# Sparse attention reworked: softmax weights transposed through the Vector engine and a DRAM round trip, key selection interleaved with head groups, and the layernorm path choice

A Trainium2 kernel in Tile, reviewed for correctness before it was run.

## The reference

~~~python
import numpy as np
import jax
import jax.numpy as jnp
def _softmax(x, axis=-1):
    return jax.nn.softmax(x, axis=axis)
def _gelu(x):
    return jax.nn.gelu(x, approximate=True)
def _silu(x):
    return jax.nn.silu(x)
def _sigmoid(x):
    return jax.nn.sigmoid(x)
def _layernorm(x, axis=-1, eps=1e-05):
    m = jnp.mean(x, axis=axis, keepdims=True)
    v = jnp.var(x, axis=axis, keepdims=True)
    return (x - m) / jnp.sqrt(v + eps)
def _scatter_add(tgt, idx, src, axis=0):
    return tgt.at[idx].add(src)
def _segment_sum(src, seg, n):
    return jax.ops.segment_sum(src, seg, n)
kernel_name = 'mk_macaron_d1_jaxref_r8_3e8491'
def setup_inputs(seed: int=0):
    np.random.seed(seed)
    _w = jnp.asarray
    def _L0_attn_setup():
        import jax, jax.numpy as jnp
        import numpy as np
        TOPK = 32
        NEG = -1e+30
        def hadamard(x):
            d = x.shape[-1]
            shape = x.shape
            x = x.reshape(-1, d)
            h = 1
            while h < d:
                x = x.reshape(-1, d // (2 * h), 2, h)
                a, b = (x[:, :, 0, :], x[:, :, 1, :])
                x = jnp.stack([a + b, a - b], axis=2).reshape(-1, d)
                h *= 2
            return (x * d ** (-0.5)).reshape(shape)
        key = jax.random.key(seed)
        ks = jax.random.split(key, 8)
        D, S, B = (256, 256, 1)
        Hi, Di, H, hd = (16, 128, 16, 128)
        w = 0.02
        return {'x': jax.random.normal(ks[0], (B, S, D), jnp.float32), 'wq_idx': jax.random.normal(ks[1], (D, Hi * Di), jnp.float32) * w, 'wk_idx': jax.random.normal(ks[2], (D, Di), jnp.float32) * w, 'w_iw': jax.random.normal(ks[3], (D, Hi), jnp.float32) * w, 'wq': jax.random.normal(ks[4], (D, H * hd), jnp.float32) * w, 'wk': jax.random.normal(ks[5], (D, hd), jnp.float32) * w, 'wv': jax.random.normal(ks[6], (D, hd), jnp.float32) * w, 'wo': jax.random.normal(ks[7], (H * hd, D), jnp.float32) * w}
    _L0_attn_in = _L0_attn_setup()
    def _L0_ffn_setup():
        import jax, jax.numpy as jnp
        import numpy as np
        B, S, D = (4, 64, 256)
        E, K, H = (8, 2, 176)
        HS = 2 * 176
        ALPHA = 0.001
        W_SCALE = 0.02
        def _moe_forward(hidden_states, gate_w, w_gate, w_up, w_down, sw_gate, sw_up, sw_down):
            b, s, d = hidden_states.shape
            x = hidden_states.reshape(-1, d)
            T = x.shape[0]
            logits = x @ gate_w
            scores = jax.nn.softmax(logits, axis=-1)
            topk_w, topk_idx = jax.lax.top_k(scores, K)
            mask = jax.nn.one_hot(topk_idx, E, dtype=scores.dtype).sum(axis=1)
            ce = mask.mean(axis=0)
            Pi = scores.mean(axis=0)
            aux_loss = (Pi * ce * E).sum() * ALPHA
            comb = jnp.zeros((T, E), dtype=x.dtype)
            comb = comb.at[jnp.arange(T)[:, None], topk_idx].add(topk_w)
            g = jax.nn.silu(jnp.einsum('td,edh->teh', x, w_gate)) * jnp.einsum('td,edh->teh', x, w_up)
            routed = jnp.einsum('teh,ehd,te->td', g, w_down, comb)
            shared = jax.nn.silu(x @ sw_gate) * (x @ sw_up) @ sw_down
            out = (routed + shared).reshape(b, s, d)
            return (out, aux_loss)
        key = jax.random.key(seed)
        ks = jax.random.split(key, 8)
        rn = lambda k, sh: jax.random.normal(k, sh, dtype=jnp.float32)
        return {'hidden_states': rn(ks[0], (B, S, D)), 'gate_w': rn(ks[1], (D, E)) * W_SCALE, 'w_gate': rn(ks[2], (E, D, H)) * W_SCALE, 'w_up': rn(ks[3], (E, D, H)) * W_SCALE, 'w_down': rn(ks[4], (E, H, D)) * W_SCALE, 'sw_gate': rn(ks[5], (D, HS)) * W_SCALE, 'sw_up': rn(ks[6], (D, HS)) * W_SCALE, 'sw_down': rn(ks[7], (HS, D)) * W_SCALE}
    _L0_ffn_in = _L0_ffn_setup()
    _d = {'L0_attn_x': _L0_attn_in['x'], 'L0_attn_wq_idx': _L0_attn_in['wq_idx'], 'L0_attn_wk_idx': _L0_attn_in['wk_idx'], 'L0_attn_w_iw': _L0_attn_in['w_iw'], 'L0_attn_wq': _L0_attn_in['wq'], 'L0_attn_wk': _L0_attn_in['wk'], 'L0_attn_wv': _L0_attn_in['wv'], 'L0_attn_wo': _L0_attn_in['wo'], 'L0_ffn_gate_w': _L0_ffn_in['gate_w'], 'L0_ffn_w_gate': _L0_ffn_in['w_gate'], 'L0_ffn_w_up': _L0_ffn_in['w_up'], 'L0_ffn_w_down': _L0_ffn_in['w_down'], 'L0_ffn_sw_gate': _L0_ffn_in['sw_gate'], 'L0_ffn_sw_up': _L0_ffn_in['sw_up'], 'L0_ffn_sw_down': _L0_ffn_in['sw_down']}
    _x0 = _d['L0_attn_x']
    _d['L0_attn_x'] = jax.random.normal(jax.random.fold_in(jax.random.key(seed), 1), (8, 256, 256), dtype=_x0.dtype)
    del _x0
    return _d
def reference(L0_attn_x, L0_attn_wq_idx, L0_attn_wk_idx, L0_attn_w_iw, L0_attn_wq, L0_attn_wk, L0_attn_wv, L0_attn_wo, L0_ffn_gate_w, L0_ffn_w_gate, L0_ffn_w_up, L0_ffn_w_down, L0_ffn_sw_gate, L0_ffn_sw_up, L0_ffn_sw_down):
    def _L0_attn_ref(x, wq_idx, wk_idx, w_iw, wq, wk, wv, wo):
        import jax, jax.numpy as jnp
        import numpy as np
        TOPK = 32
        NEG = -1e+30
        def hadamard(x):
            d = x.shape[-1]
            shape = x.shape
            x = x.reshape(-1, d)
            h = 1
            while h < d:
                x = x.reshape(-1, d // (2 * h), 2, h)
                a, b = (x[:, :, 0, :], x[:, :, 1, :])
                x = jnp.stack([a + b, a - b], axis=2).reshape(-1, d)
                h *= 2
            return (x * d ** (-0.5)).reshape(shape)
        B, S, D = x.shape
        Di = wk_idx.shape[-1]
        Hi = w_iw.shape[-1]
        hd = wk.shape[-1]
        H = wq.shape[-1] // hd
        qi = hadamard((x @ wq_idx).reshape(B, S, Hi, Di))
        ki = hadamard(x @ wk_idx)
        iw = x @ w_iw
        logits = jax.nn.relu(jnp.einsum('bthd,bsd->bhts', qi, ki))
        I = jnp.einsum('bth,bhts->bts', iw, logits)
        t = jnp.arange(S)
        causal = t[None, :, None] >= t[None, None, :]
        I = jnp.where(causal, I, NEG)
        vals, idx = jax.lax.top_k(I, TOPK)
        valid = vals > NEG / 2
        q = (x @ wq).reshape(B, S, H, hd)
        k = x @ wk
        v = x @ wv
        gather = jax.vmap(lambda kk, ii: kk[ii])
        k_sel, v_sel = (gather(k, idx), gather(v, idx))
        scores = jnp.einsum('bthd,btkd->bhtk', q, k_sel) * hd ** (-0.5)
        scores = jnp.where(valid[:, None], scores, NEG)
        p = jax.nn.softmax(scores, axis=-1)
        o = jnp.einsum('bhtk,btkd->bthd', p, v_sel)
        return o.reshape(B, S, H * hd) @ wo
    def _L0_ffn_ref(hidden_states, gate_w, w_gate, w_up, w_down, sw_gate, sw_up, sw_down):
        import jax, jax.numpy as jnp
        import numpy as np
        B, S, D = (4, 64, 256)
        E, K, H = (8, 2, 176)
        HS = 2 * 176
        ALPHA = 0.001
        W_SCALE = 0.02
        def _moe_forward(hidden_states, gate_w, w_gate, w_up, w_down, sw_gate, sw_up, sw_down):
            b, s, d = hidden_states.shape
            x = hidden_states.reshape(-1, d)
            T = x.shape[0]
            logits = x @ gate_w
            scores = jax.nn.softmax(logits, axis=-1)
            topk_w, topk_idx = jax.lax.top_k(scores, K)
            mask = jax.nn.one_hot(topk_idx, E, dtype=scores.dtype).sum(axis=1)
            ce = mask.mean(axis=0)
            Pi = scores.mean(axis=0)
            aux_loss = (Pi * ce * E).sum() * ALPHA
            comb = jnp.zeros((T, E), dtype=x.dtype)
            comb = comb.at[jnp.arange(T)[:, None], topk_idx].add(topk_w)
            g = jax.nn.silu(jnp.einsum('td,edh->teh', x, w_gate)) * jnp.einsum('td,edh->teh', x, w_up)
            routed = jnp.einsum('teh,ehd,te->td', g, w_down, comb)
            shared = jax.nn.silu(x @ sw_gate) * (x @ sw_up) @ sw_down
            out = (routed + shared).reshape(b, s, d)
            return (out, aux_loss)
        out, _aux = _moe_forward(hidden_states, gate_w, w_gate, w_up, w_down, sw_gate, sw_up, sw_down)
        return out
    x = L0_attn_x
    x = x + 0.5 * _L0_ffn_ref(_layernorm(x, axis=-1), L0_ffn_gate_w, L0_ffn_w_gate, L0_ffn_w_up, L0_ffn_w_down, L0_ffn_sw_gate, L0_ffn_sw_up, L0_ffn_sw_down)
    x = x + _L0_attn_ref(_layernorm(x, axis=-1), L0_attn_wq_idx, L0_attn_wk_idx, L0_attn_w_iw, L0_attn_wq, L0_attn_wk, L0_attn_wv, L0_attn_wo)
    x = x + 0.5 * _L0_ffn_ref(_layernorm(x, axis=-1), L0_ffn_gate_w, L0_ffn_w_gate, L0_ffn_w_up, L0_ffn_w_down, L0_ffn_sw_gate, L0_ffn_sw_up, L0_ffn_sw_down)
    return x
_drawn_inputs = setup_inputs
def setup_inputs(seed=0):
    import zlib
    import numpy as np
    out = dict(_drawn_inputs(seed))
    spreads = {}
    factors = {'L0_attn_wq': 8.0,
     'L0_attn_wk': 8.0,
     'L0_ffn_gate_w': 8.0,
     'L0_ffn_w_gate': 8.0,
     'L0_ffn_w_up': 8.0,
     'L0_ffn_w_down': 8.0,
     'L0_ffn_sw_gate': 2.748,
     'L0_ffn_sw_up': 2.726,
     'L0_ffn_sw_down': 2.718}
    for name, (base, spread) in spreads.items():
        noise = np.random.default_rng([zlib.crc32(name.encode()), seed]).standard_normal(out[name].shape)
        drawn = base * np.exp(spread * noise) if base else spread * noise
        out[name] = jnp.asarray(drawn.astype(out[name].dtype))
    for name, factor in factors.items():
        out[name] = (out[name] * factor).astype(out[name].dtype)
    return out
~~~

## The kernel before

This version passed the check below.

~~~python
from contextlib import ExitStack
import concourse.bass as bass
import concourse.tile as tile
from concourse import mybir
from concourse.masks import make_identity
from concourse._compat import with_exitstack
F32 = mybir.dt.float32
BF16 = mybir.dt.bfloat16
I32 = mybir.dt.int32
AF = mybir.ActivationFunctionType
ALU = mybir.AluOpType
AX = mybir.AxisListType
P = 128
TOPK = 32
NEG = -1e30
TAKEN = -3e38
EPS = 1e-5
@with_exitstack
def macaron_kernel(
    ctx: ExitStack,
    tc: tile.TileContext,
    x_in: bass.AP,
    wq_idx: bass.AP,
    wk_idx: bass.AP,
    w_iw: bass.AP,
    wq: bass.AP,
    wk: bass.AP,
    wv: bass.AP,
    wo: bass.AP,
    gate_w: bass.AP,
    w_gate: bass.AP,
    w_up: bass.AP,
    w_down: bass.AP,
    sw_gate: bass.AP,
    sw_up: bass.AP,
    sw_down: bass.AP,
    out: bass.AP,
):
    nc = tc.nc
    B, S, D = x_in.shape
    NT = B * S // P
    KD = D // P
    TPB = S // P
    HI = w_iw.shape[1]
    HD = wk.shape[1]
    H = wq.shape[1] // HD
    assert HI == H and wk_idx.shape[1] == HD == P and TPB == 2 and KD == 2
    E, _, HE = w_gate.shape
    HS = sw_gate.shape[1]
    K = 2
    assert E == 8 and HS == 2 * HE and HE % 2 == 0
    HH = HE // 2
    NSC = (HS + P - 1) // P
    NB = (NT * P * K) // P + E - 1
    EW = 2 * KD * HE + 2 * D
    HG = 4
    HW = 8
    SCALE = HD ** -0.5
    xr = x_in.rearrange("b s d -> (b s) d").rearrange("(n p) d -> p n d", p=P)
    outr = out.rearrange("b s d -> (b s) d").rearrange("(n p) d -> p n d", p=P)
    const = ctx.enter_context(tc.tile_pool(name="const", bufs=1))
    wts = ctx.enter_context(tc.tile_pool(name="wts", bufs=1))
    res = ctx.enter_context(tc.tile_pool(name="res", bufs=1))
    small = ctx.enter_context(tc.tile_pool(name="small", bufs=3))
    psum = ctx.enter_context(tc.tile_pool(name="psum", bufs=2, space=bass.MemoryType.PSUM))
    dram = ctx.enter_context(tc.tile_pool(name="dram", bufs=1, space=bass.MemoryType.DRAM))
    x = res.tile([P, NT, D], F32, name="x")
    xnT = res.tile([P, KD, NT * P], F32, name="xnT")
    wsg_sb = wts.tile([P, KD, HS + E], F32, name="wsg_sb")
    wsu_sb = wts.tile([P, KD, HS], F32, name="wsu_sb")
    wsd_sb = wts.tile([P, NSC, D], F32, name="wsd_sb")
    wall = wts.tile([P, E, EW], F32, name="wall")
    wi_sb = wts.tile([P, KD, HI + 1, HD], F32, name="wi_sb")
    wq_sb = wts.tile([P, KD, H * HD], F32, name="wq_sb")
    wk_sb = wts.tile([P, KD, HD], F32, name="wk_sb")
    wv_sb = wts.tile([P, KD, HD + HI], F32, name="wv_sb")
    starts = [0, 2, 4, 8, 12, NT]
    groups = [range(a, b) for a, b in zip(starts, starts[1:])]
    for g in groups:
        nc.sync.dma_start(out=x[:, g.start : g.stop, :], in_=xr[:, g.start : g.stop, :])
    nc.scalar.dma_start(out=wsg_sb[:, :, 0:HS], in_=sw_gate.rearrange("(k p) h -> p k h", p=P))
    nc.scalar.dma_start(out=wsg_sb[:, :, HS:], in_=gate_w.rearrange("(k p) e -> p k e", p=P))
    nc.sync.dma_start(out=wsu_sb, in_=sw_up.rearrange("(k p) h -> p k h", p=P))
    nfull = HS // P
    nc.sync.dma_start(
        out=wsd_sb[:, 0:nfull, :],
        in_=sw_down[0 : nfull * P, :].rearrange("(c p) d -> p c d", p=P),
    )
    tail = HS - nfull * P
    if tail:
        nc.sync.dma_start(out=wsd_sb[0:tail, nfull, :], in_=sw_down[nfull * P : HS, :])
    expert_loads, attn_loads = [], []
    def later(loads, out, in_, queue=nc.sync):
        loads.append(lambda: queue.dma_start(out=out, in_=in_))
    for k in range(KD):
        for j, w in ((0, w_gate), (1, w_up)):
            c0 = (2 * k + j) * HE
            later(
                expert_loads,
                wall[:, :, c0 : c0 + HE],
                w[:, k * P : (k + 1) * P, :].rearrange("e p h -> p e h"),
            )
    for c in range(2):
        c0 = 2 * KD * HE + c * D
        later(
            expert_loads,
            wall[0:HH, :, c0 : c0 + D],
            w_down[:, c * HH : (c + 1) * HH, :].rearrange("e h d -> h e d"),
        )
    later(attn_loads, wi_sb[:, :, HI, :], wk_idx.rearrange("(k p) d -> p k d", p=P))
    later(attn_loads, wk_sb, wk.rearrange("(k p) d -> p k d", p=P))
    later(attn_loads, wv_sb[:, :, 0:HD], wv.rearrange("(k p) d -> p k d", p=P))
    later(attn_loads, wv_sb[:, :, HD:], w_iw.rearrange("(k p) h -> p k h", p=P))
    HL = 4
    for h0 in range(0, HI, HL):
        for k in range(KD):
            later(
                attn_loads,
                wi_sb[:, k, h0 : h0 + HL, :],
                wq_idx[k * P : (k + 1) * P, h0 * HD : (h0 + HL) * HD].rearrange(
                    "p (h d) -> p h d", d=HD
                ),
            )
    for h0 in range(0, H, HL):
        for k in range(KD):
            cols = slice(h0 * HD, (h0 + HL) * HD)
            later(attn_loads, wq_sb[:, k, cols], wq[k * P : (k + 1) * P, cols])
    ident = const.tile([P, P], F32, name="ident")
    make_identity(nc, ident)
    cap = const.tile([P, P], F32, name="cap")
    cbias = const.tile([P, P], F32, name="cbias")
    for t, val in ((cap, 3e38), (cbias, 0.0)):
        nc.gpsimd.memset(t, val)
        nc.gpsimd.affine_select(
            out=t,
            in_=t,
            compare_op=ALU.is_ge,
            fill=NEG,
            base=0,
            pattern=[[-1, P]],
            channel_multiplier=1,
        )
    before = const.tile([P, P], BF16, name="before")
    nc.gpsimd.memset(before, 1.0)
    nc.gpsimd.affine_select(
        out=before,
        in_=before,
        compare_op=ALU.is_gt,
        fill=0.0,
        base=0,
        pattern=[[1, P]],
        channel_multiplier=-1,
    )
    ones = const.tile([P, P], BF16, name="ones")
    nc.gpsimd.memset(ones, 1.0)
    def counted(name, pattern, base=0, channel=0, dtype=F32, pool=const):
        t = pool.tile([P] + [n for _, n in pattern], dtype, name=name, bufs=1)
        nc.gpsimd.iota(
            t, pattern, base=base, channel_multiplier=channel,
            allow_small_or_imprecise_dtypes=True,
        )
        return t
    expert8 = counted("expert8", [[0, NT], [1, E]], base=-E)
    steps = counted("steps", [[0, E], [P, NT]])
    NA = 4
    row = counted("row", [[0, 1]], channel=1)
    tile_of = counted("tile_of", [[1, NT], [NT, K]], base=NT, dtype=BF16)
    spare = counted("spare", [[P, NB]], base=(K + 1) * NT * P, channel=1)
    magic = const.tile([P, 1], F32, name="magic")
    nc.gpsimd.memset(magic, float(0x5F3759DF))
    inner = const.tile([P, E, NT], F32, name="inner")
    nc.gpsimd.memset(inner, 1.0)
    nc.gpsimd.memset(inner[:, :, 0:1], 0.0)
    def layernorm(tiles, xn_dram=None):
        g0, n = tiles[0], len(tiles)
        mv = small.tile([P, n, 2], F32, tag="mv", name=f"mv_{g0}")
        for j, i in enumerate(tiles):
            st = small.tile([P, 6], F32, tag="st", name=f"st_{i}")
            nc.vector.bn_stats(st, x[:, i, :])
            nc.vector.bn_aggr(mv[:, j, :], st)
        ve = small.tile([P, n], F32, tag="ve", name=f"ve_{g0}")
        nc.vector.tensor_scalar(ve, mv[:, :, 1], EPS, None, ALU.add)
        rstd = small.tile([P, n], F32, tag="rstd", name=f"rstd_{g0}")
        if xn_dram is not None:
            sd = small.tile([P, n], F32, tag="sd", name=f"sd_{g0}")
            nc.scalar.activation(sd, ve, AF.Sqrt)
            nc.vector.reciprocal(rstd, sd)
        else:
            half = small.tile([P, n], I32, tag="half", name=f"half_{g0}")
            nc.vector.tensor_scalar(half, ve.bitcast(I32), 1, None, ALU.arith_shift_right)
            guess = small.tile([P, n], I32, tag="guess", name=f"guess_{g0}")
            nc.vector.tensor_tensor(
                guess, magic.to_broadcast([P, n]), half, ALU.subtract
            )
            y = guess.bitcast(F32)
            for it in range(3):
                sq = small.tile([P, n], F32, tag="sq", name=f"sq_{g0}_{it}")
                nc.vector.tensor_tensor(sq, y, y, ALU.mult)
                nc.vector.scalar_tensor_tensor(sq, sq, -0.5, ve, ALU.mult, ALU.mult)
                z = rstd
                if it < 2:
                    z = small.tile([P, n], F32, tag="z", name=f"z_{g0}_{it}")
                nc.vector.scalar_tensor_tensor(z, sq, 1.5, y, ALU.add, ALU.mult)
                y = z
        for j, i in enumerate(tiles):
            xn = small.tile([P, D], F32, tag="xn", name=f"xn_{i}", bufs=5)
            nc.vector.tensor_scalar(
                xn, x[:, i, :], mv[:, j, 0:1], rstd[:, j : j + 1], ALU.subtract, ALU.mult
            )
            if xn_dram is not None:
                nc.sync.dma_start(out=xn_dram[i * P : (i + 1) * P, :], in_=xn)
            pt = psum.tile([P, KD, P], F32, tag="C", name=f"pt_{i}")
            for k in range(KD):
                nc.tensor.transpose(pt[:, k, :], xn[:, k * P : (k + 1) * P], ident)
            nc.scalar.copy(xnT[:, :, i * P : (i + 1) * P], pt)
    def route(n, lg, place, block, pool, keep, meanwhile):
        def t(name, shape, dtype=F32):
            return pool.tile([P] + shape, dtype, tag=f"r_{name}", name=f"{name}_{n}", bufs=1)
        def wide(a, shape):
            return a.unsqueeze(len(a.shape)).to_broadcast([P] + shape)
        top = t("top", [NT, K])
        hot = t("hot", [NT, K, E])
        eq = t("eq", [NT, E])
        rest = t("rest", [NT, E])
        mx = t("mx", [NT])
        for k in range(K):
            src = lg if k == 0 else rest
            nc.vector.tensor_reduce(top[:, :, k], src, AX.X, ALU.max)
            nc.vector.tensor_tensor(eq, src, wide(top[:, :, k], [NT, E]), ALU.is_equal)
            nc.vector.tensor_tensor(eq, eq, expert8, ALU.mult)
            nc.vector.tensor_reduce(mx, eq, AX.X, ALU.min)
            nc.vector.tensor_tensor(hot[:, :, k, :], expert8, wide(mx, [NT, E]), ALU.is_equal)
            if k + 1 < K:
                nc.vector.scalar_tensor_tensor(
                    rest, hot[:, :, k, :], NEG, lg, ALU.mult, ALU.add
                )
        marks = t("marks", [NT, E], BF16)
        nc.vector.tensor_tensor(marks, hot[:, :, 0, :], hot[:, :, 1, :], ALU.add)
        pc = psum.tile([P, 2, NT, E], F32, tag="D", name=f"pc_{n}")
        nc.tensor.matmul(pc[:, 0], before, marks, start=True, stop=True)
        nc.tensor.matmul(pc[:, 1], ones, marks, start=True, stop=True)
        here = t("here", [E, NT])
        nc.vector.tensor_copy(here, pc[:, 1].rearrange("p i e -> p e i"))
        upto = t("upto", [E, NT])
        nc.vector.tensor_tensor_scan(
            upto.rearrange("p e i -> p (e i)"),
            inner.rearrange("p e i -> p (e i)"),
            here.rearrange("p e i -> p (e i)"),
            0.0,
            ALU.mult,
            ALU.add,
        )
        full = t("full", [E, NT])
        nc.vector.tensor_tensor(
            full, upto[:, :, NT - 1 : NT].to_broadcast([P, E, NT]), steps, ALU.is_gt
        )
        nblk = t("nblk", [E])
        nc.vector.tensor_reduce(nblk, full, AX.X, ALU.add)
        end = t("end", [E])
        nc.vector.tensor_tensor_scan(end, ones[:, 0:E], nblk, 0.0, ALU.mult, ALU.add)
        first = t("first", [E])
        nc.vector.tensor_tensor(first, end, nblk, ALU.subtract)
        nc.vector.tensor_tensor(upto, upto, here, ALU.subtract)
        nc.vector.scalar_tensor_tensor(
            upto, wide(first, [E, NT]), float(P), upto, ALU.mult, ALU.add
        )
        slots = t("slots", [NT, E])
        nc.vector.tensor_tensor(
            slots, pc[:, 0], upto.rearrange("p e i -> p i e"), ALU.add
        )
        nc.vector.tensor_tensor(
            hot, hot, slots.unsqueeze(2).to_broadcast([P, NT, K, E]), ALU.mult
        )
        slot = t("slot", [NT, K])
        nc.vector.tensor_reduce(slot, hot, AX.X, ALU.add)
        slot_i = t("slot_i", [NT, K], I32)
        nc.vector.tensor_copy(slot_i, slot)
        b_i = t("b_i", [NT, K], I32)
        nc.vector.tensor_scalar(b_i, slot_i, 7, None, ALU.arith_shift_right)
        b_f = t("b_f", [NT * K], BF16)
        nc.vector.tensor_copy(b_f, b_i.rearrange("p i k -> p (i k)"))
        r_f = t("r_f", [NT * K], BF16)
        nc.vector.scalar_tensor_tensor(
            r_f, b_f, -float(P), slot.rearrange("p i k -> p (i k)"), ALU.mult, ALU.add
        )
        in_block = t("in_block", [NB, NT * K], BF16)
        nc.vector.tensor_tensor(
            in_block, block, b_f.unsqueeze(1).to_broadcast([P, NB, NT * K]), ALU.is_equal
        )
        parts = t("parts", [2, NB, NT * K], BF16)
        nc.vector.tensor_scalar(parts[:, 0], in_block, row, None, ALU.mult)
        nc.vector.tensor_tensor(
            parts[:, 1],
            in_block,
            tile_of.rearrange("p i k -> p (i k)").unsqueeze(1).to_broadcast([P, NB, NT * K]),
            ALU.mult,
        )
        ats = []
        for j0 in range(0, NT * K, NA * K):
            at = pool.tile([P, P, NA * K], BF16, tag="r_at", name=f"at_{n}_{j0}", bufs=NT // NA)
            ats.append(at)
            nc.vector.tensor_tensor(
                at,
                place,
                r_f[:, j0 : j0 + NA * K].unsqueeze(1).to_broadcast([P, P, NA * K]),
                ALU.is_equal,
            )
        meanwhile()
        tk = psum.tile([P, 2, NB], F32, tag="D", name=f"tk_{n}")
        for j in range(NT * K):
            nc.tensor.matmul(
                tk,
                ats[j // (NA * K)][:, :, j % (NA * K)],
                parts[:, :, :, j],
                start=(j == 0),
                stop=(j == NT * K - 1),
            )
        tk_f = t("tk_f", [2, NB])
        nc.vector.tensor_copy(tk_f, tk)
        goes = t("goes", [NB])
        nc.vector.scalar_tensor_tensor(
            goes, tk_f[:, 1, :], float(P), tk_f[:, 0, :], ALU.mult, ALU.add
        )
        dest = keep.tile([P, NB], I32, name=f"dest_{n}", bufs=1)
        nc.vector.tensor_copy(dest, goes)
        token = keep.tile([P, NB], I32, name=f"token_{n}", bufs=1)
        nc.vector.tensor_scalar(token, dest, NT * P - 1, None, ALU.bitwise_and)
        empty = t("empty", [NB])
        nc.vector.tensor_scalar(empty, tk_f[:, 1, :], 0.0, None, ALU.is_equal)
        nc.vector.tensor_tensor(empty, empty, spare, ALU.mult)
        nc.vector.tensor_tensor(dest, goes, empty, ALU.add)
        past = t("past", [NB, E])
        nc.vector.tensor_tensor(
            past[0:1],
            end[0:1].unsqueeze(1).to_broadcast([1, NB, E]),
            block[0:1, :, 0:E],
            ALU.is_le,
        )
        of = t("of", [NB])
        nc.vector.tensor_reduce(of[0:1], past[0:1], AX.X, ALU.add)
        cols = keep.tile([P, NB], I32, name=f"cols_{n}", bufs=1)
        nc.vector.tensor_scalar(
            cols[0:1], of[0:1], float(E - 1), float(EW), ALU.min, ALU.mult
        )
        sc = t("sc", [NT, E])
        nc.vector.tensor_tensor(sc, lg, wide(top[:, :, 0], [NT, E]), ALU.subtract)
        nc.scalar.activation(sc, sc, AF.Exp)
        wt = small.tile([P, NT, K], F32, tag="wt", name=f"wt_{n}", bufs=1)
        nc.vector.tensor_tensor(wt, top, wide(top[:, :, 0], [NT, K]), ALU.subtract)
        nc.scalar.activation(wt, wt, AF.Exp)
        den = t("den", [NT])
        nc.vector.tensor_reduce(den, sc, AX.X, ALU.add)
        nc.vector.reciprocal(den, den)
        nc.vector.scalar_tensor_tensor(
            wt, wt, 0.5, wide(den, [NT, K]), ALU.mult, ALU.mult
        )
        return wt, token, dest, cols
    def ffn(n, pool, ahead, behind, store):
        xn_dram = dram.tile([NT * P, D], F32, name=f"xn_dram_{n}")
        y_dram = dram.tile([((K + 1) * NT + NB) * P, D], F32, name=f"y_dram_{n}")
        lg = pool.tile([P, NT, E], F32, tag="lg", name=f"lg_{n}", bufs=1)
        sg = {}
        for tiles in groups:
            layernorm(tiles, xn_dram)
            for load in expert_loads[0:2]:
                load()
            del expert_loads[0:2]
            for i in tiles:
                pg = psum.tile([P, HS + E], F32, tag="A", name=f"pg_{n}_{i}")
                for k in range(KD):
                    nc.tensor.matmul(
                        pg,
                        xnT[:, k, i * P : (i + 1) * P],
                        wsg_sb[:, k, :],
                        start=(k == 0),
                        stop=(k == KD - 1),
                    )
                nc.scalar.copy(lg[:, i, :], pg[:, HS:])
                sg[i] = pool.tile([P, HS], F32, tag=f"sg{i}", name=f"sg_{n}_{i}", bufs=1)
                nc.scalar.activation(sg[i], pg[:, 0:HS], AF.Silu)
        def shared(i):
            pu = psum.tile([P, HS], F32, tag="B", name=f"pu_{n}_{i}")
            for k in range(KD):
                nc.tensor.matmul(
                    pu,
                    xnT[:, k, i * P : (i + 1) * P],
                    wsu_sb[:, k, :],
                    start=(k == 0),
                    stop=(k == KD - 1),
                )
            gt = pool.tile([P, HS], F32, tag="gt", name=f"gt_{n}_{i}", bufs=2)
            nc.vector.tensor_tensor(gt, sg[i], pu, ALU.mult)
            pt = psum.tile([P, NSC, P], F32, tag="C", name=f"ptg_{n}_{i}")
            gT = pool.tile([P, NSC, P], F32, tag="gT", name=f"gT_{n}_{i}", bufs=2)
            for c in range(NSC):
                h = min(P, HS - c * P)
                nc.tensor.transpose(pt[0:h, c, :], gt[:, c * P : c * P + h], ident)
            nc.scalar.copy(gT[:, 0:nfull, :], pt[:, 0:nfull, :])
            if tail:
                nc.scalar.copy(gT[0:tail, nfull, :], pt[0:tail, nfull, :])
            po = psum.tile([P, D], F32, tag="D", name=f"po_{n}_{i}")
            for c in range(NSC):
                h = min(P, HS - c * P)
                nc.tensor.matmul(
                    po, gT[0:h, c, :], wsd_sb[0:h, c, :], start=(c == 0), stop=(c == NSC - 1)
                )
            nc.vector.scalar_tensor_tensor(x[:, i, :], po, 0.5, x[:, i, :], ALU.mult, ALU.add)
        def routed(b):
            xs = pool.tile([P, D], F32, tag="xs", name=f"xs_{n}_{b}", bufs=6)
            nc.gpsimd.indirect_dma_start(
                out=xs,
                out_offset=None,
                in_=xn_dram,
                in_offset=bass.IndirectOffsetOnAxis(ap=token[:, b : b + 1], axis=0),
            )
            px = psum.tile([P, KD, P], F32, tag="B", name=f"px_{n}_{b}")
            for k in range(KD):
                nc.tensor.transpose(px[:, k, :], xs[:, k * P : (k + 1) * P], ident)
            xsT = pool.tile([P, KD, P], F32, tag="xsT", name=f"xsT_{n}_{b}", bufs=3)
            nc.scalar.copy(xsT, px)
            c0 = nc.tensor.value_load(cols[0:1, b : b + 1], min_val=0, max_val=(E - 1) * EW)
            w = wall.rearrange("p e c -> p (e c)")
            pgu = psum.tile([P, 2, HE], F32, tag="A", name=f"pgu_{n}_{b}")
            for k in range(KD):
                nc.tensor.matmul(
                    pgu,
                    xsT[:, k, :],
                    w[:, bass.ds(c0 + 2 * k * HE, 2 * HE)],
                    start=(k == 0),
                    stop=(k == KD - 1),
                )
            sl = pool.tile([P, HE], F32, tag="sl", name=f"sl_{n}_{b}", bufs=3)
            nc.scalar.activation(sl, pgu[:, 0, :], AF.Silu)
            h = pool.tile([P, HE], F32, tag="h", name=f"h_{n}_{b}", bufs=3)
            scaled = nc.vector.tensor_tensor(h, sl, pgu[:, 1, :], ALU.mult)
            ph = psum.tile([HH, 2, P], F32, tag="C", name=f"ph_{n}_{b}")
            for c in range(2):
                nc.tensor.transpose(ph[:, c, :], h[:, c * HH : (c + 1) * HH], ident)
            hT = pool.tile([HH, 2, P], F32, tag="hT", name=f"hT_{n}_{b}", bufs=3)
            nc.vector.tensor_copy(hT, ph)
            py = psum.tile([P, D], F32, tag="D", name=f"py_{n}_{b}")
            for c in range(2):
                nc.tensor.matmul(
                    py,
                    hT[:, c, :],
                    w[0:HH, bass.ds(c0 + 2 * KD * HE + c * D, D)],
                    start=(c == 0),
                    stop=(c == 1),
                )
            y = pool.tile([P, D], F32, tag="y", name=f"y_{n}_{b}", bufs=4)
            nc.scalar.copy(y, py)
            stored = nc.gpsimd.indirect_dma_start(
                out=y_dram,
                out_offset=bass.IndirectOffsetOnAxis(ap=dest[:, b : b + 1], axis=0),
                in_=y,
                in_offset=None,
            ).ins
            tc.declare_no_dep(stored, group=f"y_{n}", reason="rows that differ")
            tc.add_to_no_dep_group(f"y_{n}", stored)
            if attn_loads:
                load = attn_loads.pop(0)()
                tc.add_manual_dep(
                    load.ins,
                    scaled.ins.name,
                    mybir.DependencyInfo(
                        mybir.DependencyClass.Sync, mybir.DependencyReason.DATA
                    ),
                    reason="spread over the blocks",
                )
        parts = y_dram[NT * P : (K + 1) * NT * P, :].rearrange("(k i p) d -> i p k d", k=K, p=P)
        def combine(i, pool, bufs):
            yg = pool.tile([P, K, D], F32, tag="yg", name=f"yg_{n}_{i}", bufs=bufs)
            nc.sync.dma_start(out=yg, in_=parts[i])
            for k in range(K):
                nc.vector.scalar_tensor_tensor(
                    x[:, i, :], yg[:, k, :], wt[:, i, k : k + 1], x[:, i, :], ALU.mult, ALU.add
                )
            if store:
                nc.sync.dma_start(out=outr[:, i, :], in_=x[:, i, :])
        def meanwhile():
            for i in range(0, ahead):
                shared(i)
        with tc.tile_pool(name=f"route{n}", bufs=1, reuse_waits="tile") as tables:
            place = counted(f"place_{n}", [[1, P], [0, NA * K]], dtype=BF16, pool=tables)
            block = counted(f"block_{n}", [[1, NB], [0, NT * K]], dtype=BF16, pool=tables)
            wt, token, dest, cols = route(n, lg, place, block, tables, pool, meanwhile)
        ahead += behind
        for i in range(ahead - behind, ahead):
            shared(i)
        for b in range(NB):
            routed(b)
        for i in range(ahead, NT):
            shared(i)
        return combine
    def project(b, h0, weights, name, pool, skip=0):
        dst = pool.tile([P, HG, S], F32, tag=name, name=f"{name}_{b}_{h0}", bufs=2)
        if skip:
            nc.gpsimd.memset(dst[:, :, 0:skip], 0.0)
        for hh in range(0, HG, 2):
            ps = psum.tile([P, 2, S - skip], F32, tag="A", name=f"p{name}_{b}_{h0}_{hh}")
            for j in range(2):
                for k in range(KD):
                    nc.tensor.matmul(
                        ps[:, j, :],
                        weights(k, h0 + hh + j),
                        xnT[:, k, b * S + skip : (b + 1) * S],
                        start=(k == 0),
                        stop=(k == KD - 1),
                    )
            copied = nc.scalar.copy(dst[:, hh : hh + 2, skip:], ps)
            if attn_loads:
                with tc.issue_after(copied.ins):
                    attn_loads.pop(0)()
        return dst
    def select_keys(b, pool):
        seq = slice(b * S, (b + 1) * S)
        kT = pool.tile([P, 2, S], F32, tag="kT", name=f"kT_{b}", bufs=2)
        pk = psum.tile([P, 2, S], F32, tag="A", name=f"pk_{b}")
        for j in range(2):
            for k in range(KD):
                nc.tensor.matmul(
                    pk[:, j, :],
                    wk_sb[:, k, :] if j == 0 else wi_sb[:, k, HI, :],
                    xnT[:, k, seq],
                    start=(k == 0),
                    stop=(k == KD - 1),
                )
        nc.scalar.copy(kT, pk)
        v = pool.tile([P, TPB, HD + HI], F32, tag="v", name=f"v_{b}", bufs=2)
        pv = psum.tile([P, TPB, HD + HI], F32, tag="D", name=f"pv_{b}")
        for c in range(TPB):
            for k in range(KD):
                nc.tensor.matmul(
                    pv[:, c, :],
                    xnT[:, k, b * S + c * P : b * S + (c + 1) * P],
                    wv_sb[:, k, :],
                    start=(k == 0),
                    stop=(k == KD - 1),
                )
        nc.vector.tensor_copy(v, pv)
        index = [
            pool.tile([P, (t + 1) * P], F32, tag=f"index{t}", name=f"index{t}_{b}", bufs=2)
            for t in range(TPB)
        ]
        for h0 in range(0, HI, HG):
            qi = project(b, h0, lambda k, h: wi_sb[:, k, h, :], "qi", pool, skip=TOPK)
            for t in range(TPB):
                ns = (t + 1) * P
                nh = 512 // ns
                for hh in range(0, HG, nh):
                    pl = psum.tile([P, nh, ns], F32, tag="B", name=f"pi_{b}_{h0}_{t}_{hh}")
                    for j in range(nh):
                        nc.tensor.matmul(
                            pl[:, j, :],
                            qi[:, hh + j, t * P : (t + 1) * P],
                            kT[:, 1, 0:ns],
                            start=True,
                            stop=True,
                        )
                    r = pool.tile([P, nh, ns], F32, tag="r", name=f"r_{b}_{h0}_{t}_{hh}", bufs=2)
                    nc.scalar.activation(r, pl, AF.Relu)
                    for j in range(nh):
                        h = h0 + hh + j
                        iw = v[:, t, HD + h : HD + h + 1]
                        if h == 0:
                            nc.vector.tensor_scalar(index[t], r[:, j, :], iw, None, ALU.mult)
                        else:
                            nc.vector.scalar_tensor_tensor(
                                index[t], r[:, j, :], iw, index[t], ALU.mult, ALU.add
                            )
        bias = []
        for t in range(TPB):
            ns = (t + 1) * P
            diag = slice(t * P, ns)
            cur = index[t]
            nc.vector.tensor_tensor(cur[:, diag], cur[:, diag], cap, ALU.min)
            for n in range(0, TOPK, 8):
                big = small.tile([P, 8], F32, tag="big", name=f"big_{b}_{t}_{n}")
                nc.vector.max(big, cur)
                nxt = pool.tile([P, ns], F32, tag=f"cur{t}", name=f"cur_{b}_{t}_{n}", bufs=2)
                nc.vector.match_replace(nxt, big, cur, TAKEN)
                cur = nxt
            mb = pool.tile([P, ns], F32, tag=f"mb{t}", name=f"mb_{b}_{t}", bufs=2)
            nc.vector.tensor_scalar(mb, cur, TAKEN / 2, NEG, ALU.is_gt, ALU.mult)
            nc.vector.tensor_tensor(mb[:, diag], mb[:, diag], cbias, ALU.add)
            bias.append(mb)
        return kT, v, bias
    def weigh(b, t, h0, qT, kT, bias, pool):
        ns = (t + 1) * P
        nh = 512 // ns
        ps = psum.tile([P, nh, ns], F32, tag="B", name=f"ps_{b}_{t}_{h0}")
        for j in range(nh):
            nc.tensor.matmul(
                ps[:, j, :],
                qT[:, h0 % HG + j, t * P : (t + 1) * P],
                kT[:, 0, 0:ns],
                start=True,
                stop=True,
            )
        s = pool.tile([P, nh, ns], F32, tag="s", name=f"s_{b}_{t}_{h0}", bufs=6)
        nc.vector.tensor_tensor(
            s, ps, bias[t].unsqueeze(1).to_broadcast([P, nh, ns]), ALU.add
        )
        mx = small.tile([P, nh], F32, tag="amx", name=f"amx_{b}_{t}_{h0}")
        nc.vector.tensor_reduce(mx, s, AX.X, ALU.max)
        nm = small.tile([P, nh], F32, tag="anm", name=f"anm_{b}_{t}_{h0}")
        nc.vector.tensor_scalar(nm, mx, -SCALE, None, ALU.mult)
        den = small.tile([P, nh], F32, tag="den", name=f"den_{b}_{t}_{h0}")
        p = s
        for j in range(nh):
            nc.scalar.activation(
                p[:, j, :],
                s[:, j, :],
                AF.Exp,
                bias=nm[:, j : j + 1],
                scale=SCALE,
                accum_out=den[:, j : j + 1],
            )
        rden = small.tile([P, nh], F32, tag="rden", name=f"rden_{b}_{t}_{h0}")
        nc.vector.reciprocal(rden, den)
        nc.gpsimd.tensor_tensor(
            p, p, rden.unsqueeze(2).to_broadcast([P, nh, ns]), ALU.mult
        )
        return p
    def gather_values(b, t, h0, at, p, v, oT, pool):
        nh = 512 // ((t + 1) * P)
        pt = psum.tile([P, t + 1, nh, P], F32, tag="C", name=f"pp_{b}_{t}_{h0}")
        for c in range(t + 1):
            for j in range(nh):
                nc.tensor.transpose(pt[:, c, j, :], p[:, j, c * P : (c + 1) * P], ident)
        pT = pool.tile([P, t + 1, nh, P], F32, tag="pT", name=f"pT_{b}_{t}_{h0}", bufs=2)
        nc.vector.tensor_copy(pT, pt)
        po = psum.tile([P, nh, P], F32, tag="D", name=f"pav_{b}_{t}_{h0}")
        for c in range(t + 1):
            nc.tensor.matmul(
                po, v[:, c, 0:HD], pT[:, c, :, :], start=(c == 0), stop=(c == t)
            )
        nc.scalar.copy(oT[:, at : at + nh, :], po)
        return nh
    def attend_sequence(b, kT, v, bias, pool):
        waiting = []
        oT = {}
        def finish():
            t, h0, p = waiting.pop(0)
            w0 = h0 - h0 % HW
            if (t, w0) not in oT:
                oT[t, w0] = pool.tile(
                    [P, HW, P], F32, tag=f"oT{t}", name=f"oT{t}_{b}_{w0}", bufs=1
                )
            nh = gather_values(b, t, h0, h0 - w0, p, v, oT[t, w0], pool)
            if h0 + nh < w0 + HW:
                return
            i = b * TPB + t
            po = psum.tile([P, D], F32, tag="D", name=f"pwo_{b}_{t}_{w0}")
            for h in range(HW):
                nc.tensor.matmul(
                    po,
                    oT[t, w0][:, h, :],
                    wo_sb[:, w0 + h, :],
                    start=(h == 0),
                    stop=(h == HW - 1),
                )
            nc.vector.tensor_tensor(x[:, i, :], po, x[:, i, :], ALU.add)
        for g0 in range(0, H, HG):
            qT = project(b, g0, lambda k, h: wq_sb[:, k, h * HD : (h + 1) * HD], "qT", pool)
            for t in range(TPB):
                nh = 512 // ((t + 1) * P)
                for h0 in range(g0, g0 + HG, nh):
                    waiting.append((t, h0, weigh(b, t, h0, qT, kT, bias, pool)))
                    if len(waiting) > 2:
                        finish()
        while waiting:
            finish()
    with tc.tile_pool(name="ffn0", bufs=3) as pool:
        combine = ffn(0, pool, ahead=9, behind=1, store=False)
    with tc.tile_pool(name="attn", bufs=3, reuse_waits="tile") as pool:
        wo_sb = pool.tile([P, H, D], F32, tag="wo", name="wo_sb", bufs=1)
        wor = wo.rearrange("(h p) d -> p h d", p=P)
        for h0 in range(0, H, 2):
            later(attn_loads, wo_sb[:, h0 : h0 + 2, :], wor[:, h0 : h0 + 2, :], nc.scalar)
        def begin(b0, b1):
            tiles = range(b0 * TPB, b1 * TPB)
            for i in tiles:
                combine(i, small, 3)
            layernorm(tiles)
        begin(0, 1)
        begin(1, 2)
        chosen = select_keys(0, pool)
        for b in range(B):
            if b % 2 == 0 and b + 4 <= B:
                begin(b + 2, b + 4)
            following = select_keys(b + 1, pool) if b + 1 < B else None
            attend_sequence(b, *chosen, pool)
            chosen = following
    with tc.tile_pool(name="ffn1", bufs=3, reuse_waits="tile") as pool:
        combine = ffn(1, pool, ahead=7, behind=1, store=True)
        with tc.tile_pool(name="late", bufs=1, reuse_waits="tile") as late:
            for i in range(NT):
                combine(i, late, 8)
_INS = [
    "L0_attn_x",
    "L0_attn_wq_idx",
    "L0_attn_wk_idx",
    "L0_attn_w_iw",
    "L0_attn_wq",
    "L0_attn_wk",
    "L0_attn_wv",
    "L0_attn_wo",
    "L0_ffn_gate_w",
    "L0_ffn_w_gate",
    "L0_ffn_w_up",
    "L0_ffn_w_down",
    "L0_ffn_sw_gate",
    "L0_ffn_sw_up",
    "L0_ffn_sw_down",
]
_OUTS = [((8, 256, 256), "float32")]
def kernel(**inputs):
    import numpy as _np
    import concourse.bacc as _bacc
    import concourse.tile as _tile
    from concourse import mybir as _mybir
    from concourse.bass_utils import run_bass_kernel_spmd as _run
    nc = _bacc.Bacc("TRN2", target_bir_lowering=False, num_devices=1)
    arrays, args = {}, []
    for name in _INS:
        a = _np.ascontiguousarray(inputs[name])
        arrays[f"in_{name}_dram"] = a
        args.append(
            nc.dram_tensor(
                f"in_{name}_dram", a.shape, _mybir.dt.from_np(a.dtype), kind="ExternalInput"
            ).ap()
        )
    for i, (shape, dtype) in enumerate(_OUTS):
        dt = _mybir.dt.from_np(_np.dtype(dtype))
        args.append(nc.dram_tensor(f"out_{i}_dram", shape, dt, kind="ExternalOutput").ap())
    with _tile.TileContext(nc) as tc:
        macaron_kernel(tc, *args)
    r = _run(nc, [arrays], core_ids=[0])
    got = tuple(r.results[0][f"out_{i}_dram"] for i in range(len(_OUTS)))
    return got[0]
~~~

## The change

The attention stage stops using TensorE transposes and PSUM for the softmax weights. Each group of four heads is transposed in 32×32 blocks on the Vector engine, stored to a DRAM scratch tile, and loaded back so that keys lie on partitions. Scoring of the next sequence's keys is spread over the current sequence's head groups, and a queue of pending groups now runs across sequence boundaries to hide the DMA latency. The second FFN's layernorm uses the integer-seeded Newton reciprocal root instead of the ScalarE square root.

~~~diff
--- before.py
+++ after.py
@@ -55,8 +55,10 @@
     EW = 2 * KD * HE + 2 * D
     HG = 4
     HW = 8
     SCALE = HD ** -0.5
+    WAIT = 3
+    YB = 1
     xr = x_in.rearrange("b s d -> (b s) d").rearrange("(n p) d -> p n d", p=P)
     outr = out.rearrange("b s d -> (b s) d").rearrange("(n p) d -> p n d", p=P)
     const = ctx.enter_context(tc.tile_pool(name="const", bufs=1))
     wts = ctx.enter_context(tc.tile_pool(name="wts", bufs=1))
@@ -170,9 +172,9 @@
     nc.gpsimd.memset(magic, float(0x5F3759DF))
     inner = const.tile([P, E, NT], F32, name="inner")
     nc.gpsimd.memset(inner, 1.0)
     nc.gpsimd.memset(inner[:, :, 0:1], 0.0)
-    def layernorm(tiles, xn_dram=None):
+    def layernorm(tiles, xn_dram=None, table=False):
         g0, n = tiles[0], len(tiles)
         mv = small.tile([P, n, 2], F32, tag="mv", name=f"mv_{g0}")
         for j, i in enumerate(tiles):
             st = small.tile([P, 6], F32, tag="st", name=f"st_{i}")
@@ -180,9 +182,9 @@
             nc.vector.bn_aggr(mv[:, j, :], st)
         ve = small.tile([P, n], F32, tag="ve", name=f"ve_{g0}")
         nc.vector.tensor_scalar(ve, mv[:, :, 1], EPS, None, ALU.add)
         rstd = small.tile([P, n], F32, tag="rstd", name=f"rstd_{g0}")
-        if xn_dram is not None:
+        if table:
             sd = small.tile([P, n], F32, tag="sd", name=f"sd_{g0}")
             nc.scalar.activation(sd, ve, AF.Sqrt)
             nc.vector.reciprocal(rstd, sd)
         else:
@@ -360,9 +362,9 @@
         y_dram = dram.tile([((K + 1) * NT + NB) * P, D], F32, name=f"y_dram_{n}")
         lg = pool.tile([P, NT, E], F32, tag="lg", name=f"lg_{n}", bufs=1)
         sg = {}
         for tiles in groups:
-            layernorm(tiles, xn_dram)
+            layernorm(tiles, xn_dram, table=(n == 0))
             for load in expert_loads[0:2]:
                 load()
             del expert_loads[0:2]
             for i in tiles:
@@ -525,9 +527,9 @@
                     start=(k == 0),
                     stop=(k == KD - 1),
                 )
         nc.scalar.copy(kT, pk)
-        v = pool.tile([P, TPB, HD + HI], F32, tag="v", name=f"v_{b}", bufs=2)
+        v = pool.tile([P, TPB, HD + HI], F32, tag="v", name=f"v_{b}", bufs=3)
         pv = psum.tile([P, TPB, HD + HI], F32, tag="D", name=f"pv_{b}")
         for c in range(TPB):
             for k in range(KD):
                 nc.tensor.matmul(
@@ -541,9 +543,9 @@
         index = [
             pool.tile([P, (t + 1) * P], F32, tag=f"index{t}", name=f"index{t}_{b}", bufs=2)
             for t in range(TPB)
         ]
-        for h0 in range(0, HI, HG):
+        def add_heads(h0):
             qi = project(b, h0, lambda k, h: wi_sb[:, k, h, :], "qi", pool, skip=TOPK)
             for t in range(TPB):
                 ns = (t + 1) * P
                 nh = 512 // ns
@@ -567,111 +569,119 @@
                         else:
                             nc.vector.scalar_tensor_tensor(
                                 index[t], r[:, j, :], iw, index[t], ALU.mult, ALU.add
                             )
-        bias = []
-        for t in range(TPB):
-            ns = (t + 1) * P
-            diag = slice(t * P, ns)
-            cur = index[t]
-            nc.vector.tensor_tensor(cur[:, diag], cur[:, diag], cap, ALU.min)
-            for n in range(0, TOPK, 8):
-                big = small.tile([P, 8], F32, tag="big", name=f"big_{b}_{t}_{n}")
-                nc.vector.max(big, cur)
-                nxt = pool.tile([P, ns], F32, tag=f"cur{t}", name=f"cur_{b}_{t}_{n}", bufs=2)
-                nc.vector.match_replace(nxt, big, cur, TAKEN)
-                cur = nxt
-            mb = pool.tile([P, ns], F32, tag=f"mb{t}", name=f"mb_{b}_{t}", bufs=2)
-            nc.vector.tensor_scalar(mb, cur, TAKEN / 2, NEG, ALU.is_gt, ALU.mult)
-            nc.vector.tensor_tensor(mb[:, diag], mb[:, diag], cbias, ALU.add)
-            bias.append(mb)
-        return kT, v, bias
-    def weigh(b, t, h0, qT, kT, bias, pool):
+        def choose():
+            bias = []
+            for t in range(TPB):
+                ns = (t + 1) * P
+                diag = slice(t * P, ns)
+                cur = index[t]
+                nc.vector.tensor_tensor(cur[:, diag], cur[:, diag], cap, ALU.min)
+                for n in range(0, TOPK, 8):
+                    big = small.tile([P, 8], F32, tag="big", name=f"big_{b}_{t}_{n}")
+                    nc.vector.max(big, cur)
+                    nxt = pool.tile([P, ns], F32, tag=f"cur{t}", name=f"cur_{b}_{t}_{n}", bufs=2)
+                    nc.vector.match_replace(nxt, big, cur, TAKEN)
+                    cur = nxt
+                mb = pool.tile([P, ns], BF16, tag=f"mb{t}", name=f"mb_{b}_{t}", bufs=2)
+                nc.vector.tensor_scalar(mb, cur, TAKEN / 2, NEG, ALU.is_gt, ALU.mult)
+                nc.vector.tensor_tensor(mb[:, diag], mb[:, diag], cbias, ALU.add)
+                bias.append(mb)
+            return bias
+        return kT, v, add_heads, choose
+    QS = 32
+    NQ = P // QS
+    def weigh(b, t, g0, qT, kT, bias, pool):
         ns = (t + 1) * P
         nh = 512 // ns
-        ps = psum.tile([P, nh, ns], F32, tag="B", name=f"ps_{b}_{t}_{h0}")
-        for j in range(nh):
-            nc.tensor.matmul(
-                ps[:, j, :],
-                qT[:, h0 % HG + j, t * P : (t + 1) * P],
-                kT[:, 0, 0:ns],
-                start=True,
-                stop=True,
-            )
-        s = pool.tile([P, nh, ns], F32, tag="s", name=f"s_{b}_{t}_{h0}", bufs=6)
-        nc.vector.tensor_tensor(
-            s, ps, bias[t].unsqueeze(1).to_broadcast([P, nh, ns]), ALU.add
-        )
-        mx = small.tile([P, nh], F32, tag="amx", name=f"amx_{b}_{t}_{h0}")
+        s = pool.tile([P, HG, ns], F32, tag=f"s{t}", name=f"s_{b}_{t}_{g0}", bufs=2)
+        for j0 in range(0, HG, nh):
+            ps = psum.tile([P, nh, ns], F32, tag="B", name=f"ps_{b}_{t}_{g0}_{j0}")
+            for j in range(nh):
+                nc.tensor.matmul(
+                    ps[:, j, :],
+                    qT[:, j0 + j, t * P : (t + 1) * P],
+                    kT[:, 0, 0:ns],
+                    start=True,
+                    stop=True,
+                )
+            nc.vector.tensor_tensor(
+                s[:, j0 : j0 + nh, :],
+                ps,
+                bias[t].unsqueeze(1).to_broadcast([P, nh, ns]),
+                ALU.add,
+            )
+        mx = small.tile([P, HG], F32, tag="amx", name=f"amx_{b}_{t}_{g0}")
         nc.vector.tensor_reduce(mx, s, AX.X, ALU.max)
-        nm = small.tile([P, nh], F32, tag="anm", name=f"anm_{b}_{t}_{h0}")
+        nm = small.tile([P, HG], F32, tag="anm", name=f"anm_{b}_{t}_{g0}")
         nc.vector.tensor_scalar(nm, mx, -SCALE, None, ALU.mult)
-        den = small.tile([P, nh], F32, tag="den", name=f"den_{b}_{t}_{h0}")
-        p = s
-        for j in range(nh):
+        den = small.tile([P, HG], F32, tag="den", name=f"den_{b}_{t}_{g0}")
+        for j in range(HG):
             nc.scalar.activation(
-                p[:, j, :],
+                s[:, j, :],
                 s[:, j, :],
                 AF.Exp,
                 bias=nm[:, j : j + 1],
                 scale=SCALE,
                 accum_out=den[:, j : j + 1],
             )
-        rden = small.tile([P, nh], F32, tag="rden", name=f"rden_{b}_{t}_{h0}")
+        rden = small.tile([P, HG], F32, tag="rden", name=f"rden_{b}_{t}_{g0}")
         nc.vector.reciprocal(rden, den)
         nc.gpsimd.tensor_tensor(
-            p, p, rden.unsqueeze(2).to_broadcast([P, nh, ns]), ALU.mult
-        )
-        return p
-    def gather_values(b, t, h0, at, p, v, oT, pool):
-        nh = 512 // ((t + 1) * P)
-        pt = psum.tile([P, t + 1, nh, P], F32, tag="C", name=f"pp_{b}_{t}_{h0}")
-        for c in range(t + 1):
-            for j in range(nh):
-                nc.tensor.transpose(pt[:, c, j, :], p[:, j, c * P : (c + 1) * P], ident)
-        pT = pool.tile([P, t + 1, nh, P], F32, tag="pT", name=f"pT_{b}_{t}_{h0}", bufs=2)
-        nc.vector.tensor_copy(pT, pt)
-        po = psum.tile([P, nh, P], F32, tag="D", name=f"pav_{b}_{t}_{h0}")
+            s, s, rden.unsqueeze(2).to_broadcast([P, HG, ns]), ALU.mult
+        )
+        nb = ns // QS
+        sq = pool.tile([P, nb, HG, QS], F32, tag=f"sq{t}", name=f"sq_{b}_{t}_{g0}", bufs=YB)
+        nc.vector.transpose(sq, s.rearrange("p h (n k) -> p n h k", n=nb))
+        sq_dram = dram.tile(
+            [P, nb, HG * QS], F32, tag=f"sq_dram{t}", name=f"sq_dram_{b}_{t}_{g0}", bufs=3
+        )
+        nc.gpsimd.dma_start(out=sq_dram, in_=sq.rearrange("p n h k -> p n (h k)"))
+        pT = s.rearrange("p h (q r) -> p (h q r)", q=1).rearrange(
+            "p (c q r) -> p c q r", c=t + 1, q=NQ
+        )
+        placed = sq_dram.rearrange("(q k) (c n) r -> n k c q r", q=NQ, n=NQ)
+        for n in range(NQ):
+            for c in range(t + 1):
+                nc.sync.dma_start(out=pT[n * QS : (n + 1) * QS, c], in_=placed[n, :, c])
+        return pT
+    def gather_values(b, t, g0, at, pT, v, oT):
+        po = psum.tile([P, NQ, HG, QS], F32, tag="D", name=f"pav_{b}_{t}_{g0}")
         for c in range(t + 1):
             nc.tensor.matmul(
-                po, v[:, c, 0:HD], pT[:, c, :, :], start=(c == 0), stop=(c == t)
-            )
-        nc.scalar.copy(oT[:, at : at + nh, :], po)
-        return nh
-    def attend_sequence(b, kT, v, bias, pool):
-        waiting = []
-        oT = {}
-        def finish():
-            t, h0, p = waiting.pop(0)
-            w0 = h0 - h0 % HW
-            if (t, w0) not in oT:
-                oT[t, w0] = pool.tile(
-                    [P, HW, P], F32, tag=f"oT{t}", name=f"oT{t}_{b}_{w0}", bufs=1
-                )
-            nh = gather_values(b, t, h0, h0 - w0, p, v, oT[t, w0], pool)
-            if h0 + nh < w0 + HW:
-                return
-            i = b * TPB + t
-            po = psum.tile([P, D], F32, tag="D", name=f"pwo_{b}_{t}_{w0}")
-            for h in range(HW):
-                nc.tensor.matmul(
-                    po,
-                    oT[t, w0][:, h, :],
-                    wo_sb[:, w0 + h, :],
-                    start=(h == 0),
-                    stop=(h == HW - 1),
-                )
-            nc.vector.tensor_tensor(x[:, i, :], po, x[:, i, :], ALU.add)
-        for g0 in range(0, H, HG):
-            qT = project(b, g0, lambda k, h: wq_sb[:, k, h * HD : (h + 1) * HD], "qT", pool)
-            for t in range(TPB):
-                nh = 512 // ((t + 1) * P)
-                for h0 in range(g0, g0 + HG, nh):
-                    waiting.append((t, h0, weigh(b, t, h0, qT, kT, bias, pool)))
-                    if len(waiting) > 2:
-                        finish()
-        while waiting:
-            finish()
+                po.rearrange("p q h k -> p (q h k)"),
+                v[:, c, 0:HD],
+                pT[:, c].rearrange("p q r -> p (q r)"),
+                start=(c == 0),
+                stop=(c == t),
+            )
+        nc.scalar.copy(
+            oT[:, at : at + HG, :].rearrange("p h (q k) -> p q h k", q=NQ), po
+        )
+    waiting = []
+    def finish(pool):
+        b, t, g0, v, oTs, pT = waiting.pop(0)
+        w0 = g0 - g0 % HW
+        if (t, w0) not in oTs:
+            oTs[t, w0] = pool.tile(
+                [P, HW, P], F32, tag=f"oT{t}", name=f"oT{t}_{b}_{w0}", bufs=1
+            )
+        oT = oTs[t, w0]
+        gather_values(b, t, g0, g0 - w0, pT, v, oT)
+        if g0 + HG < w0 + HW:
+            return
+        i = b * TPB + t
+        po = psum.tile([P, D], F32, tag="D", name=f"pwo_{b}_{t}_{w0}")
+        for h in range(HW):
+            nc.tensor.matmul(
+                po,
+                oT[:, h, :],
+                wo_sb[:, w0 + h, :],
+                start=(h == 0),
+                stop=(h == HW - 1),
+            )
+        nc.vector.tensor_tensor(x[:, i, :], po, x[:, i, :], ALU.add)
     with tc.tile_pool(name="ffn0", bufs=3) as pool:
         combine = ffn(0, pool, ahead=9, behind=1, store=False)
     with tc.tile_pool(name="attn", bufs=3, reuse_waits="tile") as pool:
         wo_sb = pool.tile([P, H, D], F32, tag="wo", name="wo_sb", bufs=1)
@@ -684,15 +694,33 @@
                 combine(i, small, 3)
             layernorm(tiles)
         begin(0, 1)
         begin(1, 2)
-        chosen = select_keys(0, pool)
+        kT, v, add_heads, choose = select_keys(0, pool)
+        for h0 in range(0, HI, HG):
+            add_heads(h0)
+        bias = choose()
         for b in range(B):
-            if b % 2 == 0 and b + 4 <= B:
-                begin(b + 2, b + 4)
-            following = select_keys(b + 1, pool) if b + 1 < B else None
-            attend_sequence(b, *chosen, pool)
-            chosen = following
+            if b + 1 < B:
+                kT1, v1, add_heads, choose = select_keys(b + 1, pool)
+            oTs = {}
+            for g0 in range(0, H, HG):
+                if b % 2 == 0 and g0 % (2 * HG) == 0 and b + 4 <= B:
+                    begin(b + 2 + g0 // (2 * HG), b + 3 + g0 // (2 * HG))
+                if b + 1 < B:
+                    add_heads(g0)
+                    if g0 + HG == H:
+                        bias1 = choose()
+                qT = project(b, g0, lambda k, h: wq_sb[:, k, h * HD : (h + 1) * HD], "qT", pool)
+                for t in range(TPB):
+                    pT = weigh(b, t, g0, qT, kT, bias, pool)
+                    waiting.append((b, t, g0, v, oTs, pT))
+                    if len(waiting) > WAIT:
+                        finish(pool)
+            if b + 1 < B:
+                kT, v, bias = kT1, v1, bias1
+        while waiting:
+            finish(pool)
     with tc.tile_pool(name="ffn1", bufs=3, reuse_waits="tile") as pool:
         combine = ffn(1, pool, ahead=7, behind=1, store=True)
         with tc.tile_pool(name="late", bufs=1, reuse_waits="tile") as late:
             for i in range(NT):
~~~

## The check

The check is the build for the chip, then a run in the instruction-level simulator with its race detector on. The run must end, and the outputs must be finite and agree with the reference within bounds. The ways it can end:

A. it passes
B. a data race: two accesses to the same memory (SBUF, PSUM or DRAM) that nothing orders, a PSUM bank conflict among them
C. a semaphore race: a wait that different increments can meet, or an increment or clear that is not ordered with a wait and can change what the wait sees
D. deadlock or hang: instructions wait on each other for ever, whether the build finds the cycle, the simulator stops, or the run times out
E. NaN or inf turns up in an output or on the way
F. wrong values: finite, but they differ from the reference by more than the check allows
G. a read of memory that was never written or still holds another tile's data, or an access out of bounds
H. the build refuses the kernel: no space, an operand or instruction that the hardware rules do not allow, or a check of the builder such as low-precision accumulation
I. the chip stops the program with an error

## The review, before the run

**Layout of the round trip (highest risk).**
- The VectorE page of the Trainium skill says its transpose works on independent 32×32 blocks. With the view `p n h k`, this gives `sq[32q+k, n, h, r] = s[32q+r, h, 32n+k]`.
- `placed` is `sq_dram[(q k), (c n), r]` read as `n k c q r`. So `pT[32n+k, c, q, 32h+r]` holds query `32q+r`, head `h`, key `128c+32n+k`.
- The partition is therefore the key within chunk `c`, which matches `v[:, c, 0:HD]`.
- The product comes out in (q, h, r) order, and the final copy writes it through `"p h (q k) -> p q h k"`. This is consistent.
- The view of `s` has r = 4·128(t+1)/(4(t+1)) = 128 = HG·QS. The `NQ`×(t+1) loads cover all of it, so no byte is stale or unwritten.

**`s` reused as `pT`.** The writers are VectorE, ScalarE and GpSimd, then `nc.vector.transpose` reads it, then the Sync DMAs overwrite it. Both views belong to one tile, so the write-after-read is tracked. The loads also wait on `sq_dram`, which itself follows the transpose.

**Slots.**
- `s{t}` has two slots. Entries alternate t=0, t=1 and `finish` runs once the list reaches four. `weigh` for the third t=0 entry comes after the first t=0 entry's matmuls, so at most two are live per tag.
- `sq{t}` has one slot, freed by its own store.
- `v` has three slots. When `select_keys(b+1)` writes, the queue can hold three entries of b−1, so b−1, b and b+1 are live. In code order, two slots would have been too few.
- `kT` and `mb` have two slots. All reads of b−1 lie in `add_heads`, `choose` and `weigh`, traced before the write for b+1.
- `oT{t}` has one slot. The FIFO queue completes the eight-head window before the next one is written, and `oTs` is a separate dict per sequence.
- In code order every slot is released by earlier instructions, so no slot cycle appears.

**SBUF space (tight).**
- Persistent pools per partition: const 3,872 + wts 83,648 + res 32,768 + small 12,736 = 133,024 bytes.
- The attention pool is 78,720 bytes: wo 16,384; qi and qT 16,384; kT 4,096; v 3,456; index 3,072; r 4,096; cur 3,072; mb 1,536; s 12,288; sq 6,144; oT 8,192.
- The sum is 211,744, against about 208 KiB (224 − 16 KiB on the SBUF page). About 1.2 KB is left. An FP32 `mb` would exceed the limit, so BF16 is needed here.

**PSUM.** Four tags of two banks are unchanged. `ps` and `pav` are 512 FP32 each, exactly one bank. `pav` accumulates over `c` with one start, and nothing interleaves in its bank.

**Sequence order.** `begin` at g0 = 0 and 8 for b = 0, 2, 4 produces sequences 2 to 7. Sequence 2 is ready before b=1 needs it, and sequence 3 before b=2. `choose` runs after the fourth `add_heads`. The tail `while waiting` drains inside the attention pool.

**Weights.** The eight `wo_sb` loads are popped by the eight projection copies of sequence 0, before any `finish`.

**Numerics.**
- `mb` takes 0, about −1e30 or about −2e30, all finite in BF16. Added to the scores they still give exp = 0.
- Every row keeps its own key, so the row maximum is finite.
- The Newton path already served the attention layernorm. Three steps take a 3% seed down to FP32 rounding, and the row scale does not change expert ranks.

**DRAM.** `sq_dram` is fully written by the GpSimd DMA before Sync reads it. The runs are 512 bytes or longer, and descriptor counts are small.

**Least trusted place.** `nc.vector.transpose(sq, s.rearrange("p h (n k) -> p n h k", n=nb))` is an FP32 transpose with three free dimensions and a permuted input. It relies on the builder accepting that pattern and on blocks being taken in stream order. Second is the SBUF margin.

Chances: A 0.79, B 0.03, C 0.01, D 0.03, E 0.01, F 0.05, G 0.02, H 0.05, I 0.01.

Forecast: A

## The result

The version passed the check. It also gave the right result on a Trainium2 chip.

## Why

The result shows that the whole of the new path holds. No run with a part left out is shown, so the account below rests on the code and on that one pass.

**Layout.** `nc.vector.transpose(sq, s.rearrange("p h (n k) -> p n h k", n=nb))` leaves partition 32q+k, block n, head h, column r holding the weight of query 32q+r for key 32n+k. `placed = sq_dram.rearrange("(q k) (c n) r -> n k c q r", q=NQ, n=NQ)` splits the block index as 4c+n. The loads therefore put key 128c+32n+k on partition 32n+k of chunk c, the row order of `v[:, c, 0:HD]`.

Writing `(n c)` there would leave t=0 unchanged, since it has one chunk. At t=1 it would pair weights with the wrong values, giving finite wrong output. This was not run.

The product has columns in (q, h, k) order. The copy into `oT[:, at : at + HG, :].rearrange("p h (q k) -> p q h k", q=NQ)` restores head-major order before the `wo_sb` matmuls.

**One tile used twice.** `pT` is a view of `s`. The loads that overwrite `s` read `sq_dram`. The GpSimd DMA fills `sq_dram` from `sq`, and the transpose that reads `s` fills `sq`. The overwrite therefore follows the last read of the weights by data dependence, as well as by the tracking of the shared tile. The loads cover the four partition groups and every chunk, so no old weight is left for the matmul.

**Slots.** With `WAIT = 3` the queue holds at most three entries when `weigh` begins. The entries alternate in t, so at most one entry of a tag is pending when its third tile is due, and two slots of `s{t}` suffice.

At the start of a trip b ≥ 1 with b + 1 < B the three queued entries all belong to sequence b−1 and still need its `v`, while b and b+1 need theirs. That makes three, as `bufs=3` gives. With two slots, the waiter in code order would be the copy into `v` inside `select_keys(b + 1, pool)`. The holders would be the `gather_values` matmuls of b−1, which come later, in `finish`. Whether the scheduler could have moved those matmuls ahead was not run.

**Values bound to an entry.** `waiting.append((b, t, g0, v, oTs, pT))` carries its own `v` and `oTs`, so an entry finished during the next sequence still uses its own values and output windows. `bias1 = choose()` is kept apart until `kT, v, bias = kT1, v1, bias1`. Assigning it directly to `bias` would have masked the last head group of b with the choice of b+1. This was not run.

**Space.** By count, the attention stage needs 211,744 bytes per partition out of about 208 KiB. An FP32 `mb` adds 1,536 and passes that figure. Neither `mb` in FP32 nor `YB = 2`, which adds 6,144 bytes, was run.

**Numerics.** The BF16 mask needs only 0 or about −1e30 or −2e30. Rounding such a number changes nothing, because its exponential is zero once an unmasked key sets the maximum. The first FFN keeps the square root through `table=(n == 0)`. The second uses the Newton form that the attention layernorm already used before the change.

The evidence does not settle the exact space the builder had left, the instruction order the scheduler chose, or how far the outputs lay from the bounds.

## On a chip

A simulator pass leaves open whether the 32×32 transpose with a permuted input and the DMA round trip behave the same on silicon; the chip run shown gave the right result. One right run does not prove timing: the DMA page of the Trainium skill says two DMAs on one engine or queue are not ordered and that the full completion count is what shows the data has landed, so the store of `sq_dram` and its loads depend on Tile's waits.

## The review in hindsight

The forecast was right. The deciding step was the index trace from `s` through `sq` and `placed` to `pT`, ending in "The partition is therefore the key within chunk `c`". The slot count across the sequence boundary showed why `v` has three live tiles in code order. The SBUF margin, which the review named second among its doubts, was accepted by the build. The place named least trusted, the permuted FP32 transpose, was accepted by the build and gave right values.

One argument was wrong. "Every row keeps its own key" does not hold for queries from 32 on, whose own key may fall outside the best 32. What the code gives is weaker and enough. `cap` holds later keys down to −1e30, so with at least 32 causal keys all picks are causal, and with fewer every causal key is picked. Some causal key therefore has bias 0 in every row. The conclusion stood.

## What to carry to other kernels

When a transpose is rerouted through blocks and a scratch buffer, write the index of one element after every view and check it against the other matmul operand, with the larger chunk count as well as the smaller. When a work queue is made to span loop trips, count the live tiles of every tag at the trip boundary, and check that each queued entry carries its own handles. When on-chip memory is nearly full, add up bytes per partition before judging a dtype or a buffer count.
